# A change to a kernel

A Trainium2 kernel in raw Bass. Each change is traced through the code before it is run; then its result is given, and at the end why.

## The inputs

From the reference program:

~~~python
kernel_name = 'mk_flamingo_gated_d1_seqx_r4_356c52'
~~~

The reference program's inputs, by name, type and shape:

~~~text
x: float32 [32, 128, 512]
ctx_2048: float32 [32, 128, 512]
g_xattn: float32 [1]
g_ffn: float32 [1]
L0_xattn_q_w: float32 [512, 512]
L0_xattn_q_b: float32 [512]
L0_xattn_k_w: float32 [512, 512]
L0_xattn_k_b: float32 [512]
L0_xattn_v_w: float32 [512, 512]
L0_xattn_v_b: float32 [512]
L0_xattn_k_img_w: float32 [512, 512]
L0_xattn_k_img_b: float32 [512]
L0_xattn_v_img_w: float32 [512, 512]
L0_xattn_v_img_b: float32 [512]
L0_xattn_o_w: float32 [512, 512]
L0_xattn_o_b: float32 [512]
L0_xattn_norm_q_w: float32 [512]
L0_xattn_norm_k_w: float32 [512]
L0_xattn_norm_k_img_w: float32 [512]
L0_ffn_W_fc: float32 [2048, 512]
L0_ffn_W_proj: float32 [512, 2048]
~~~

## The kernel

This version passes the check below. Parts that the changes do not touch are left out, as marked.

~~~python
from contextlib import ExitStack
import concourse.bass as bass
from concourse import mybir
F32 = mybir.dt.float32
F16 = mybir.dt.float16
BF16 = mybir.dt.bfloat16
ALU = mybir.AluOpType
ACT = mybir.ActivationFunctionType
AX = mybir.AxisListType
P = 128
LN_EPS = 1e-5
QK_EPS = 1e-6
# ... lines 13 to 24 left out
def gated_cross_attention_kernel(nc, x, ctx_t, gains, wq_t, wk_t, wv_t, wo_t, q_b, k_b, o_b, norm_q, norm_k, v_b,
                                 w_fc_t, w_proj_t, out):
    NT = x.shape[0]
    D = x.shape[2]
    C = D // P
    HID = w_fc_t.shape[2]
    M = HID // P
    HD = 32
    H = D // HD
# ... lines 34 to 37 left out
    LAG = 4
    NU = HID * D // (P * 512)
    HALVES = 11
    TD = 3
    TABS = 4
    TAHEAD = 3
    PR = 3
    assert C == 4 and M == 4 * UP and H == 16 and NT % J == 0
    stack = ExitStack()
    with stack:
        def sb(name, shape, dt=F32):
            return stack.enter_context(nc.sbuf_tensor(name, shape, dt))
        def sem(name):
# ... lines 51 to 64 stand in the diff
        exp_bias = sb("exp_bias", [P, H])
        ones_col = sb("ones_col", [P, 1])
# ... lines 67 to 78 left out
        qb_sb = sb("qb_sb", [P, D])
        kb_sb = sb("kb_sb", [P, D])
        qk_norm = sb("qk_norm", [P, D])
        o_const = sb("o_const", [P, D])
        vb_col = sb("vb_col", [P, C])
# ... lines 84 to 128 left out
        qt = sb("qt", [P, 2, D], F16)
        kt = sb("kt", [P, 2, D], F16)
# ... lines 131 to 138 stand in the diff
        attn = pt[0][:, :, :].rearrange("p n k -> p (n k)").bitcast(F32)
        at_rows = sb("at_rows", [P, 2, D], F16)
# ... lines 141 to 157 left out
        big = sb("big", [P, 4 * C * 512])
        stage = [big[:, s * 2048:(s + 1) * 2048] for s in range(4)]
# ... lines 160 to 165 stand in the diff
        consts_ready = sem("consts_ready")
        zeros_ready, ident_ready = sem("zeros_ready"), sem("ident_ready")
        gain_in_ready, qb_in_ready, kb_in_ready, nq_in_ready, nk_in_ready, ob_in_ready, vb_in_ready = (
            sem(n) for n in ("gain_in_ready", "qb_in_ready", "kb_in_ready", "nq_in_ready", "nk_in_ready", "ob_in_ready",
                             "vb_in_ready"))
        stage_in = sems("stage_in", 4)
        w_top_spread, w_top_ready, w_scale_ready, w_hi_ready = (
            sem(n) for n in ("w_top_spread", "w_top_ready", "w_scale_ready", "w_hi_ready"))
# ... lines 174 to 181 left out
        tern_ready = sem("tern_ready")
# ... lines 183 to 194 left out
        qraw_ready, kraw_ready, qss_ready, kss_ready = (
            sem(n) for n in ("qraw_ready", "kraw_ready", "qss_ready", "kss_ready"))
        qms_ready, qrms_ready, kms_ready, krms_ready, kw_ready, qkn_ready = (
            sem(n) for n in ("qms_ready", "qrms_ready", "kms_ready", "krms_ready", "kw_ready", "qkn_ready"))
        qhi_ready, qlo_ready, khi_ready, klo_ready, vhi_ready, vlo_ready = (
            sem(n) for n in ("qhi_ready", "qlo_ready", "khi_ready", "klo_ready", "vhi_ready", "vlo_ready"))
        qt_in, kt_in = sem("qt_in"), sem("kt_in")
        s_done = sem("s_done")
        top_ready, bias_ready = sem("top_ready"), sem("bias_ready")
        pt_in = sems("pt_in", 4)
        attn_set = sem("attn_set")
# ... lines 206 to 211 stand in the diff
            sem(n) for n in ("xb_ready", "x1_ready", "ln2_ready", "ln2_rstd_ready", "x1n_ready", "ft_in", "fhi_ready",
                             "flo_ready"))
        up_done, relu_ready, hhi_ready, h_ready, hlo_ready, hh_ready, hsum_ready = (
            sem(n) for n in ("up_done", "relu_ready", "hhi_ready", "h_ready", "hlo_ready", "hh_ready", "hsum_ready"))
        hms_ready, hrms_ready, hgain_ready = (sem(n) for n in ("hms_ready", "hrms_ready", "hgain_ready"))
        hss_done = sem("hss_done")
        down_done, out_ready = (sem(n) for n in ("down_done", "out_ready"))
        block = stack.enter_context(nc.Block())
        def need(eng, s, n):
            if n > 0:
                eng.wait_ge(s, n)
# ... lines 223 to 235 left out
        def _(sp):
            def load_x(t, b):
                need(sp, x1_ready, t - 3)
                sp.dma_start(x_sb[b][:, :], x[bass.ds(t, 1), :, :]).then_inc(x_in[b], 16)
            def load_context(t, par):
                need(sp, clo_ready, t - 1)
                sp.dma_start(ctx_sb[par][:, :], ctx_t[bass.ds(t, 1), :, :]).then_inc(ctx_in[par], 16)
            def load_weight(s, w):
                sp.dma_start(stage[s], w).then_inc(stage_in[s], 16)
            def load_small(dst, src, done):
                sp.dma_start(dst[:, :], src).then_inc(done, 16)
# ... lines 247 to 261 left out
            def transpose_x(t):
                sp.wait_ge(xlo_ready, t + 1)
                sp.wait_ge(q_done, t)
                sp.dma_start_transpose(chunks(xt), flat(x_rows)).then_inc(xt_in, 16)
            def transpose_q(t):
                sp.wait_ge(qlo_ready, t + 1)
                need(sp, s_done, t)
                sp.dma_start_transpose(chunks(qt), flat(q_rows)).then_inc(qt_in, 16)
            def transpose_k(t):
                sp.wait_ge(klo_ready, t + 1)
                need(sp, s_done, t)
                sp.dma_start_transpose(chunks(kt), flat(k_rows)).then_inc(kt_in, 16)
            def transpose_x1(t):
                sp.wait_ge(flo_ready, t + 1)
                need(sp, up_done, 2 * UP * (t // 2 - 1))
                sp.dma_start_transpose(ft[t // 2 % 2][:, :, t % 2 * P:(t % 2 + 1) * P], flat(x1_rows)).then_inc(ft_in, 16)
# ... lines 278 to 289 left out
            def store(t, i):
                sp.wait_ge(out_ready, t + 1)
                sp.dma_start(out[bass.ds(t, 1), :, :], out_sb[i % 2][:, :]).then_inc(out_free[i % 2], 16)
# ... lines 293 to 301 left out
            def slot(t):
# ... lines 303 to 315 left out
                if t + 3 < NT:
                    load_x(t + 3, (t + 3) % 4)
                    load_context(t + 3, (t + 3) % 2)
                if t + 2 < NT:
# ... lines 320 to 417 stand in the diff
                slot(t)
            last_transposes()
# ... lines 420 to 424 left out
        def _(pe):
            def first_rows():
                pe.wait_ge(consts_ready, 5)
                pe.wait_ge(xn_ready, 1)
                for c in range(C):
                    last = nc.tensor.transpose(tr_a[:, c * P:(c + 1) * P], xn[:, c * P:(c + 1) * P], ident[:, :])
# ... lines 431 to 492 left out
            def ternary_pair(p, t=0):
# ... lines 494 to 499 left out
                if p < NU // 2:
                    need(pe, attn_ready, 2 * t - 1)
                    for k in range(8):
                        last = nc.tensor.matmul(fc_ps[:, 16 * p + 2 * k:16 * p + 2 * k + 2], abs_w[p % TABS][:, k * P:(k + 1) * P],
                                                group_mean[:, 0:P:GROUP], start=True, stop=True)
                    last.then_inc(fc_cols, 1)
            def ternary_half(n):
# ... lines 507 to 509 left out
            def scores(t):
                pe.wait_ge(qt_in, 16 * t + 16)
                pe.wait_ge(kt_in, 16 * t + 16)
                pe.wait_ge(qraw_ready, t + 1)
# ... lines 514 to 519 stand in the diff
                        for b in range(4):
                            row = slice(b * HD, (b + 1) * HD)
                            last = nc.tensor.matmul(score_ps[b][:, col], q[row, col], k[row, col], start=(n == 0),
                                                    stop=(n == 2))
                last.then_inc(s_done, 1)
            def values(t):
# ... lines 526 to 532 left out
                for b in range(4):
                    pe.wait_ge(pt_in[b], 16 * t + 16)
                    for u in range(4):
                        h = 4 * u + b
                        q = slice(u * P, (u + 1) * P)
                        dst = pv_ps[b // 2][:, b % 2, u, :]
# ... lines 539 to 544 stand in the diff
                    pe.wait_ge(w_lo_ready[3], 1)
                pe.wait_ge(ctx_top_ready, min(NT, t + 3))
# ... lines 547 to 555 left out
            def spread_fc_top():
                pe.wait_ge(fc_top_part, 1)
                spread(mix_ps, fc_top[:, :], fc_top_spread)
# ... lines 559 to 580 left out
            def next_values(t):
                pe.wait_ge(plo_ready, 4 * t + 3)
                project(v_ps, ct_hi, ct_lo, 2, v_done)
# ... lines 584 to 592 left out
            def slot(t):
# ... lines 594 to 604 left out
                if more:
                    next_keys(t)
# ... lines 607 to 613 stand in the diff
                    next_context(t)
                ffn_down(s + 1 - LAG, range(0, 4 if more else 16), mix_ps)
# ... lines 616 to 641 left out
            def last_piece(n):
                ffn_up(NG, n // UP, n % UP, score_ps[1 + n % 3], 3)
            spread_context(0, up_b)
# ... lines 645 to 748 stand in the diff
            for t in range(6, NT - 1):
# ... lines 750 to 768 left out
        def _(act):
            def copy_hi(dst, src, done, scale=1.0):
                nc.scalar.activation(dst, src, ACT.Copy, scale=scale).then_inc(done, 1)
            def x_hi_first():
                act.wait_ge(xt_done, 1)
                copy_hi(xt_hi, tr_a[:, :], xhi_ready)
# ... lines 775 to 870 left out
            def gains_of():
                act.wait_ge(gain_in_ready, 16)
                nc.scalar.activation(gain[:, :], gain_in[:, :], ACT.Tanh).then_inc(gain_ready, 1)
# ... lines 874 to 885 left out
            def attention_hi(t):
                act.wait_ge(attn_ready, 2 * t + 2)
                need(act, at_in, 16 * t)
                copy_hi(at_rows[:, 0, :], attn[:, :], ahi_ready)
            def key_squares(t):
# ... lines 891 to 896 stand in the diff
                more = not last_slot(t)
                halves((s - 1) // J, (s - 1) % J, 3)
# ... lines 899 to 918 left out
                if more:
                    k_hi(t + 1)
                    q_hi(t + 1)
# ... lines 922 to 927 stand in the diff
                halves(g, j, 2)
                squares(g, j, 1)
                relu(g, j, 3, up_ps)
                squares(g, j, 2)
            def closing_slot():
# ... lines 933 to 967 left out
                squares(g, 3, 2)
# ... lines 969 to 1165 stand in the diff
                slot(t)
# ... lines 1167 to 1173 left out
        def _(dve):
# ... lines 1175 to 1220 left out
            def x_lo(t):
                need(dve, xt_in, 16 * (t - 1))
                sub_lo(x_rows[:, 1, :], xn[:, :], x_rows[:, 0, :], xhi_ready, t + 1, xlo_ready)
# ... lines 1224 to 1295 left out
            def normed_lo(t):
                need(dve, ft_in, 16 * t)
                sub_lo(x1_rows[:, 1, :], x1n[:, :], x1_rows[:, 0, :], fhi_ready, t + 1, flo_ready)
# ... lines 1299 to 1322 left out
            def x1_stats(t, j):
# ... lines 1324 to 1326 left out
            def attention(t, i):
                inv = p_inv[:, 8 * i:8 * i + 8].rearrange("p (b u) -> p b u", u=4)
                dve.wait_ge(pv_done, 4 * t + 2 * i + 2)
                nc.vector.reciprocal(inv, pv_ps[i][:, :, :, HD]).then_inc(pinv_ready, 1)
                dve.wait_ge(pinv_ready, 2 * t + i + 1)
                need(dve, ahi_ready, t)
# ... lines 1333 to 1338 stand in the diff
                ins.then_inc(dve_step, 1)
# ... lines 1340 to 1344 left out
            def weight_scale(s, spread):
# ... lines 1346 to 1372 left out
            def next_rows(t):
                x_stats(t, t % 4, t // J + 1)
            def next_context(t):
                context_max(t, t % 2, t // 2 + 1)
# ... lines 1377 to 1387 left out
            def attention_lo(t):
                need(dve, at_in, 16 * t)
                sub_lo(at_rows[:, 1, :], attn[:, :], at_rows[:, 0, :], ahi_ready, t + 1, alo_ready)
            def score_tops(t):
                for b in range(4):
                    score_top(t, b)
# ... lines 1394 to 1396 left out
            def slot(t):
# ... lines 1398 to 1419 left out
                x1_stats(s, j)
# ... lines 1421 to 1428 stand in the diff
                if more:
# ... lines 1430 to 1453 left out
            def attention_constants():
                nc.vector.memset(v_hi[:, :, HD:HD + 1], 1.0).then_inc(attn_set, 1)
                nc.vector.memset(v_lo[:, :, HD:HD + 1], 0.0).then_inc(attn_set, 1)
# ... lines 1457 to 1473 left out
            def exp_scale_of():
# ... lines 1475 to 1477 left out
            def fc_top_of():
                dve.wait_ge(fc_cols, NU // 2)
                nc.vector.tensor_reduce(fc_top[:, :], fc_ps, AX.X, ALU.max).then_inc(fc_top_part, 1)
            def constants():
# ... lines 1482 to 1484 left out
                nc.vector.memset(group_mean[0:GROUP, 0:GROUP], 0.5 / GROUP).then_inc(consts_ready, 1)
# ... lines 1486 to 1727 stand in the diff
            hidden_mean_square(NG, 0)
# ... lines 1729 to 1734 left out
        def _(pool):
# ... lines 1736 to 1760 left out
            def q_norm(t):
                rms(t, q_ss, qss_ready, q_ms, qms_ready, QK_SCALE, q_rms, qrms_ready, qlo_ready)
# ... lines 1763 to 1768 left out
            def k_rms_of(t):
                rms(t, k_ss, kss_ready, k_ms, kms_ready, 1.0, k_rms, krms_ready, klo_ready)
# ... lines 1771 to 1799 left out
            def x1_norm(t, j):
                need(pool, flo_ready, t)
                norm_rows(t, x1[j][:, :], ln2_in, ln2_ready, ln2_rstd, ln2_rstd_ready, x1n[:, :], x1n_ready)
# ... lines 1803 to 1864 left out
            def norm_product():
                pool.wait_ge(nq_in_ready, 16)
                pool.wait_ge(nk_in_ready, 16)
                nc.gpsimd.tensor_tensor(qk_norm[:, :], qk_norm[:, :], nk_in[:, :], ALU.mult).then_inc(norms_ready, 1)
# ... lines 1869 to 1928 stand in the diff
            hidden_sum(1, 0, 2)
# ... lines 1930 to 1972 left out
~~~

## The check

Each version is built for the chip and then run in the instruction-level simulator with its race detector on. The run must end, and the outputs must be finite and agree with the reference within bounds. A version can fail by a data race, a semaphore race, a deadlock, NaN or inf, wrong values, a read of memory that it has not written, or a refusal by the build. The simulator fills memory that was never written with NaN and refuses most reads of bytes that still belong to an earlier tile.

## Change 1, to the kernel above

~~~diff
--- before.py
+++ after.py
@@ -51,14 +51,19 @@
             return stack.enter_context(nc.semaphore(name))
         def sems(name, n):
             return [sem(f"{name}{i}") for i in range(n)]
-        score_ps = [stack.enter_context(nc.psum_tensor(f"score_ps{i}", [P, 512], F32)) for i in range(4)]
+        score_pair = stack.enter_context(nc.psum_tensor("score_pair", [P, 1024], F32))
+        score_ps = [score_pair[:, 0:512], score_pair[:, 512:1024]]
+        score_ps += [stack.enter_context(nc.psum_tensor(f"score_ps{i}", [P, 512], F32)) for i in (2, 3)]
         k_ps, q_ps, v_ps = score_ps[0:3]
         up_pair = stack.enter_context(nc.psum_tensor("up_pair", [P, 1024], F32))
         up_ps, up_b = up_pair[:, 0:512], up_pair[:, 512:1024]
-        mix_ps, tr_a = (stack.enter_context(nc.psum_tensor(n, [P, 512], F32)) for n in ("mix_ps", "tr_a"))
+        mix_pair = stack.enter_context(nc.psum_tensor("mix_pair", [P, 1024], F32))
+        mix_ps, tr_a = mix_pair[:, 0:512], mix_pair[:, 512:1024]
         o_ps = tr_a
         fc_ps = mix_ps[:, 512 - 8 * NU:512]
         pv_ps = [bank[:, 0:8 * (HD + 1)].rearrange("p (b u d) -> p b u d", b=2, d=HD + 1) for bank in (mix_ps, tr_a)]
+        wide_ps = [pair[:, :].rearrange("p (b k) -> p b k", b=2)[:, :, 0:8 * (HD + 1)].rearrange("p b (u c) -> p b u c", u=4)
+                   for pair in (mix_pair, score_pair)]
         ident = sb("ident", [P, P])
         ident_b = sb("ident_b", [P, P], BF16)
         m_top = sb("m_top", [P, H])
@@ -131,8 +136,8 @@
         qt_hi, qt_lo = qt[:, 0, :], qt[:, 1, :]
         kt_hi, kt_lo = kt[:, 0, :], kt[:, 1, :]
         warm_rows = w_hi[0][:, 0, 0:384]
-        v_hi = sb("v_hi", [P, H, HD + 1], F16)
-        v_lo = sb("v_lo", [P, H, HD + 1], F16)
+        v_both = sb("v_both", [P, H, 2 * (HD + 1)], F16)
+        v_hi, v_lo = v_both[:, :, 0:HD + 1], v_both[:, :, HD + 1:2 * (HD + 1)]
         p_inv = sb("p_inv", [P, H])
         p_rows = [sb(f"p_rows{i}", [P, 2, 512], F16) for i in range(PR)]
         pt = [sb(f"pt{i}", [P, 2, 512], F16) for i in range(4)]
@@ -160,6 +165,7 @@
         ht_hi, ht_lo = ([big[:, o + 4096 * i:o + 4096 * i + 2048].bitcast(F16) for i in range(2)] for o in (0, 2048))
         abs_w = [sb(f"abs_w{i}", [P, 1024], BF16) for i in range(TABS)]
         t_scale = [out_sb[0][:, :].bitcast(BF16), sb("t_scale1", [P, 1024], BF16), out_sb[1][:, :].bitcast(BF16)]
+        pv_lo = t_scale[1][:, :].bitcast(F32).rearrange("p (i b u d) -> p i b u d", i=2, b=2, u=4)
         vb_wide = x1[0][:, :].rearrange("p (c k) -> p c k", c=C)
         ob_in = x1[1]
         nk_in = x1[2]
@@ -206,6 +212,7 @@
         exp_scale_ready = sem("exp_scale_ready")
         exp_ready, phi_ready, plo_ready, pv_done = (
             sem(n) for n in ("exp_ready", "phi_ready", "plo_ready", "pv_done"))
+        attn_sum, pv_lo_ready = sem("attn_sum"), sem("pv_lo_ready")
         pinv_ready, attn_ready, ahi_ready, alo_ready, at_in = (
             sem(n) for n in ("pinv_ready", "attn_ready", "ahi_ready", "alo_ready", "at_in"))
         xb_ready, x1_ready, ln2_ready, ln2_rstd_ready, x1n_ready, ft_in, fhi_ready, flo_ready = (
@@ -320,98 +327,98 @@
                     transpose_x(t + 2)
                 if s >= 0 and t >= 3:
                     transpose_x1(s)
+            load_x(0, 0)
+            load_weight(0, wq_t)
             load_context(0, 0)
-            load_weight(0, wq_t)
-            load_x(0, 0)
             load_weight(1, wk_t)
+            load_x(1, 1)
+            load_small(kb_sb, k_b, kb_in_ready)
+            load_small(nk_in, norm_k, nk_in_ready)
+            load_small(qb_sb, q_b, qb_in_ready)
+            load_weight(2, wv_t)
+            load_small(vb_col, v_b, vb_in_ready)
+            load_weight(3, wo_t)
+            load_small(qk_norm, norm_q, nq_in_ready)
+            load_ternary(0)
             load_small(gain_in, gains, gain_in_ready)
-            load_small(qk_norm, norm_q, nq_in_ready)
-            load_small(vb_col, v_b, vb_in_ready)
-            load_small(qb_sb, q_b, qb_in_ready)
-            load_small(nk_in, norm_k, nk_in_ready)
-            load_weight(2, wv_t)
+            load_x(2, 2)
+            load_ternary(1)
             load_context(1, 1)
-            load_weight(3, wo_t)
-            load_small(kb_sb, k_b, kb_in_ready)
-            load_x(1, 1)
-            load_ternary(0)
-            load_x(2, 2)
             load_context(2, 0)
+            transpose_q(0)
             load_x(3, 3)
+            transpose_k(0)
+            load_ternary(2)
             load_small(ob_in, o_b, ob_in_ready)
-            transpose_q(0)
-            transpose_k(0)
+            transpose_p(0, 0)
             transpose_x(1)
-            load_ternary(1)
-            load_ternary(2)
-            transpose_p(0, 0)
-            load_context(3, 1)
             transpose_p(0, 1)
+            transpose_p(0, 3)
             transpose_p(0, 2)
-            transpose_p(0, 3)
             transpose_k(1)
             transpose_q(1)
             transpose_at(0)
             transpose_x(2)
-            load_ternary(3)
             transpose_p(1, 0)
             load_x(4, 0)
             transpose_p(1, 1)
+            load_context(3, 1)
             transpose_p(1, 2)
             transpose_p(1, 3)
+            load_ternary(3)
             load_ternary(4)
+            transpose_q(2)
             transpose_k(2)
-            transpose_q(2)
             transpose_at(1)
+            load_context(4, 0)
+            transpose_x(3)
             transpose_x1(0)
+            transpose_p(2, 0)
+            load_context(5, 1)
+            transpose_p(2, 2)
+            transpose_p(2, 1)
             load_ternary(5)
-            transpose_x(3)
-            transpose_p(2, 0)
-            load_context(4, 0)
-            transpose_p(2, 1)
-            transpose_p(2, 2)
             transpose_p(2, 3)
             load_ternary(6)
+            load_x(5, 1)
             transpose_k(3)
             transpose_q(3)
+            transpose_x(4)
             transpose_at(2)
-            load_x(5, 1)
             transpose_x1(1)
-            transpose_x(4)
             transpose_p(3, 0)
-            load_context(5, 1)
             load_ternary(7)
+            load_x(6, 2)
+            load_context(6, 0)
             transpose_p(3, 1)
             transpose_p(3, 2)
             transpose_p(3, 3)
             transpose_k(4)
             transpose_q(4)
-            load_context(6, 0)
+            transpose_at(3)
             transpose_x(5)
-            transpose_at(3)
-            load_x(6, 2)
             transpose_p(4, 0)
             transpose_p(4, 1)
             transpose_p(4, 2)
+            load_x(7, 3)
             transpose_p(4, 3)
             transpose_x1(2)
+            transpose_x1(3)
+            transpose_k(5)
+            transpose_q(5)
             transpose_at(4)
             load_context(7, 1)
-            transpose_q(5)
-            transpose_k(5)
-            transpose_x1(3)
             transpose_x(6)
+            transpose_p(5, 0)
+            transpose_p(5, 1)
             load_context(8, 0)
-            transpose_p(5, 0)
-            load_x(7, 3)
             transpose_p(5, 2)
-            transpose_p(5, 1)
             transpose_p(5, 3)
             transpose_k(6)
             transpose_q(6)
-            store(0, 0)
             transpose_at(5)
             transpose_x1(4)
+            store(0, 0)
             transpose_x(7)
             load_x(8, 0)
             for t in range(6, NT - 1):
@@ -514,6 +521,7 @@
                 pe.wait_ge(kraw_ready, t + 1)
                 pe.wait_ge(vlo_ready, t + 1)
                 need(pe, plo_ready, 4 * t)
+                need(pe, attn_ready, 2 * t)
                 for u in range(4):
                     col = slice(u * P, (u + 1) * P)
                     for n, (q, k) in enumerate(((qt_hi, kt_hi), (qt_hi, kt_lo), (qt_lo, kt_hi))):
@@ -539,6 +547,22 @@
                         nc.tensor.matmul(dst, pt[b][:, 0, q], v_hi[:, h, :], start=True, stop=False)
                         nc.tensor.matmul(dst, pt[b][:, 0, q], v_lo[:, h, :], start=False, stop=False)
                         last = nc.tensor.matmul(dst, pt[b][:, 1, q], v_hi[:, h, :], start=False, stop=True)
+                    last.then_inc(pv_done, 1)
+            def wide_values(t):
+                need(pe, x1_ready, t)
+                need(pe, out_ready, t - LAG)
+                for b in range(4):
+                    pe.wait_ge(pt_in[b], 16 * t + 16)
+                    if b == 2:
+                        pe.wait_ge(kraw_ready, t + 2)
+                    if b == 3:
+                        pe.wait_ge(qraw_ready, t + 2)
+                    for u in range(4):
+                        h = 4 * u + b
+                        q = slice(u * P, (u + 1) * P)
+                        dst = wide_ps[b // 2][:, b % 2, u, :]
+                        nc.tensor.matmul(dst, pt[b][:, 0, q], v_both[:, h, :], start=True, stop=False)
+                        last = nc.tensor.matmul(dst[:, 0:HD + 1], pt[b][:, 1, q], v_hi[:, h, :], start=False, stop=True)
                     last.then_inc(pv_done, 1)
             def project_out(t):
                 if t == 0:
@@ -607,7 +631,7 @@
                     next_queries(t)
                     ffn_up(g, j, 1, up_ps)
                 ffn_up(g, j, 2, up_b)
-                values(t)
+                wide_values(t)
                 if more:
                     next_values(t)
                 if t + 2 < NT:
@@ -645,104 +669,104 @@
             spread_weight(0, up_b)
             first_rows()
             spread_weight(1, up_b)
+            warm(3)
             project_first(q_ps, xt_hi, xhi_ready, xt_lo, xlo_ready, 0, q_done)
             spread_weight(2, up_b)
+            warm(4)
+            warm(6)
             project_first(k_ps, ct_hi, chi_ready, ct_lo, clo_ready, 1, k_done)
+            spread_weight(3, up_ps)
             project_first(v_ps, ct_hi, chi_ready, ct_lo, clo_ready, 2, v_done)
-            spread_weight(3, up_ps)
             spread_context(1, up_ps[:, P:2 * P])
             ternary_pair(0)
+            ternary_pair(1)
+            scores(0)
             constant_row()
-            scores(0)
-            ternary_pair(1)
-            warm(3)
-            warm(4)
-            warm(6)
             next_keys(0)
             next_queries(0)
             next_values(0)
             values(0)
+            warm(5, 1)
             next_context(0)
             ternary_pair(2, 1)
             ternary_pair(3, 1)
             warm(5, 1)
+            warm(4, 1)
             scores(1)
-            warm(5, 1)
+            ternary_pair(4, 1)
             project_out(0)
-            warm(4, 1)
-            ternary_pair(4, 1)
             next_keys(1)
             next_queries(1)
             next_values(1)
             values(1)
+            next_context(1)
             ternary_pair(5, 2)
-            next_context(1)
             ternary_pair(6, 2)
             ternary_pair(7, 2)
             scores(2)
             project_out(1)
-            spread_fc_top()
             next_keys(2)
             next_queries(2)
             ternary_pair(8)
+            ternary_pair(9)
+            spread_fc_top()
             next_values(2)
-            ternary_pair(9)
             values(2)
             warm(5, 3)
             next_context(2)
+            ternary_pair(10)
             warm(6, 3)
-            ternary_pair(10)
+            warm(6, 3)
             scores(3)
+            warm(4, 3)
             project_out(2)
             ffn_up(0, 2, 0, up_ps, 1)
-            warm(6, 3)
             next_keys(3)
+            ffn_up(0, 2, 1, up_ps, 1)
             ternary_half(22)
-            ffn_up(0, 2, 1, up_ps, 1)
             next_queries(3)
+            next_values(3)
             ternary_half(23)
-            ffn_up(0, 2, 2, up_ps, 1)
-            warm(4, 3)
-            next_values(3)
             ternary_half(24)
             values(3)
-            ffn_up(0, 2, 3, up_ps, 1)
-            next_context(3)
+            ffn_up(0, 2, 2, up_ps, 1)
+            warm(6, 4)
             warm(6, 4)
             ternary_half(25)
-            ternary_half(26)
+            next_context(3)
+            ffn_up(0, 2, 3, up_ps, 1)
             scores(4)
             ffn_up(0, 3, 0, up_ps, 1)
-            warm(6, 4)
+            ternary_half(26)
+            warm(4, 4)
+            project_out(3)
             ternary_half(27)
-            project_out(3)
             ffn_up(0, 3, 1, up_ps, 1)
             next_keys(4)
-            warm(4, 4)
+            ternary_half(28)
             next_queries(4)
-            ternary_half(28)
+            next_values(4)
+            ternary_half(29)
             ffn_up(0, 3, 2, up_ps, 1)
-            ternary_half(29)
+            ternary_half(30)
             values(4)
-            next_values(4)
+            ternary_half(31)
+            ffn_down(0, range(0, 4), mix_ps)
             ffn_up(0, 3, 3, up_ps, 1)
-            ternary_half(30)
-            ffn_down(0, range(0, 4), mix_ps)
             next_context(4)
             ffn_down(0, range(4, 12), mix_ps)
-            ternary_half(31)
             scores(5)
             project_out(4)
+            square_sums(0)
             ffn_up(1, 0, 0, up_b)
-            square_sums(0)
             ffn_up(1, 0, 1, up_ps)
             next_keys(5)
             next_queries(5)
             ffn_down(0, range(12, 15), mix_ps)
             ffn_down(0, range(15, 16), mix_ps)
-            ffn_up(1, 0, 2, up_b)
             next_values(5)
             values(5)
+            ffn_up(1, 0, 2, up_b)
             ffn_up(1, 0, 3, up_ps)
             next_context(5)
             ffn_down(1, range(0, 4), mix_ps)
@@ -891,6 +915,12 @@
                 square_sum(t, k_raw, kraw_ready, k_ss, kss_ready, qss_ready, t)
             def query_squares(t):
                 square_sum(t, q_raw, qraw_ready, q_ss, qss_ready, kss_ready, t + 1)
+            def values_low(t, i):
+                act.wait_ge(pv_done, 4 * t + 2 * i + 2)
+                if t == 6:
+                    act.wait_ge(tern_ready, NU)
+                need(act, attn_sum, 2 * (t - 6))
+                nc.scalar.activation(pv_lo[:, i], wide_ps[i][:, :, :, HD + 1:2 * HD + 1], ACT.Copy).then_inc(pv_lo_ready, 1)
             def slot(t):
                 s = t - 1
                 g, j = s // J, s % J
@@ -922,6 +952,8 @@
                 normed_hi(s)
                 halves(g, j, 1)
                 relu(g, j, 2, up_b)
+                values_low(t, 0)
+                values_low(t, 1)
                 attention_hi(t)
                 if more:
                     v_hi_of(t + 1)
@@ -969,197 +1001,197 @@
                 halves(g, 3, 3)
                 squares(g, 3, 3)
             weight_sum(0)
+            x_hi_first()
             weight_hi(0)
-            x_hi_first()
-            gains_of()
             weight_hi(1)
             weight_sum(2)
             context_hi(0, 0)
+            weight_sum(3)
+            weight_hi(2)
+            ternary_abs(0)
             square_sum(0, q_raw, qraw_ready, q_ss, qss_ready, kss_ready, 0)
-            weight_hi(2)
-            weight_sum(3)
+            ternary_abs(1)
+            ternary_abs(2)
+            ternary_abs(3)
+            v_hi_of(0)
             square_sum(0, k_raw, kraw_ready, k_ss, kss_ready, qss_ready, 1)
-            ternary_abs(0)
             q_hi(0)
-            ternary_abs(1)
-            v_hi_of(0)
             k_hi(0)
+            ternary_sign(0)
+            gains_of()
+            x_hi(1)
             raw_scale(0)
-            x_hi(1)
-            ternary_sign(0)
+            raw_scale(1)
             context_hi(1, 1)
             weight_hi(3)
+            exps(0, 0)
+            probs_hi(0, 0)
+            exps(0, 1)
+            exps(0, 2)
+            probs_hi(0, 1)
+            probs_hi(0, 2)
+            exps(0, 3)
+            probs_hi(0, 3)
             ternary_sign(1)
-            exps(0, 0)
-            exps(0, 1)
-            probs_hi(0, 0)
-            probs_hi(0, 1)
-            raw_scale(1)
-            exps(0, 2)
-            exps(0, 3)
-            probs_hi(0, 2)
-            probs_hi(0, 3)
-            ternary_abs(2)
+            ternary_sign(2)
             key_squares(1)
-            ternary_sign(2)
             ternary_sign(3)
             ternary_sign(4)
             query_squares(1)
             k_hi(1)
             q_hi(1)
+            raw_scale(2)
             v_hi_of(1)
-            ternary_abs(3)
+            ternary_sign(5)
             attention_hi(0)
-            raw_scale(2)
-            ternary_sign(5)
             x_hi(2)
-            context_hi(2, 0)
             ternary_abs(4)
             raw_scale(3)
+            context_hi(2, 0)
             exps(1, 0)
             probs_hi(1, 0)
             exps(1, 1)
+            probs_hi(1, 1)
             exps(1, 2)
-            probs_hi(1, 1)
             probs_hi(1, 2)
             exps(1, 3)
-            ternary_abs(5)
             probs_hi(1, 3)
             key_squares(2)
+            normed_hi(0)
+            ternary_abs(5)
+            query_squares(2)
             raw_scale(4)
-            query_squares(2)
-            normed_hi(0)
+            x_hi(3)
+            v_hi_of(2)
+            q_hi(2)
             k_hi(2)
+            raw_scale(5)
             ternary_abs(6)
             ternary_abs(7)
-            q_hi(2)
-            raw_scale(5)
-            v_hi_of(2)
+            raw_scale(6)
             attention_hi(1)
-            raw_scale(6)
-            x_hi(3)
+            context_hi(3, 1)
             ternary_sign(6)
             ternary_sign(7)
-            context_hi(3, 1)
+            exps(2, 0)
+            exps(2, 1)
+            probs_hi(2, 0)
+            probs_hi(2, 1)
+            exps(2, 2)
+            exps(2, 3)
+            probs_hi(2, 2)
+            raw_scale(7)
+            ternary_abs(8)
+            probs_hi(2, 3)
             ternary_sign(8)
             ternary_sign(9)
-            exps(2, 0)
-            raw_scale(7)
-            probs_hi(2, 0)
-            exps(2, 1)
-            exps(2, 2)
-            probs_hi(2, 1)
-            probs_hi(2, 2)
-            exps(2, 3)
+            raw_scale(8)
+            ternary_abs(9)
             key_squares(3)
-            probs_hi(2, 3)
-            ternary_abs(8)
-            ternary_abs(9)
             query_squares(3)
+            normed_hi(1)
+            raw_scale(9)
             k_hi(3)
             q_hi(3)
-            raw_scale(8)
+            x_hi(4)
             ternary_abs(10)
+            attention_hi(2)
+            v_hi_of(3)
             ternary_sign(10)
-            normed_hi(1)
-            v_hi_of(3)
-            attention_hi(2)
-            raw_scale(9)
             ternary_sign(11)
+            ternary_sign(12)
+            ternary_abs(11)
+            context_hi(4, 0)
             raw_scale(10)
-            ternary_sign(12)
-            context_hi(4, 0)
-            x_hi(4)
             exps(3, 0)
             exps(3, 1)
             probs_hi(3, 0)
+            probs_hi(3, 1)
             exps(3, 2)
-            probs_hi(3, 1)
+            probs_hi(3, 2)
             relu(0, 2, 0, up_ps)
-            ternary_abs(11)
+            exps(3, 3)
+            x_hi(5)
+            probs_hi(3, 3)
             halves(0, 2, 0)
+            squares(0, 2, 0)
             ternary_abs(12)
-            probs_hi(3, 2)
             key_squares(4)
             relu(0, 2, 1, up_ps)
-            exps(3, 3)
-            probs_hi(3, 3)
             k_hi(4)
-            x_hi(5)
             query_squares(4)
-            squares(0, 2, 0)
+            ternary_sign(13)
+            q_hi(4)
+            v_hi_of(4)
+            normed_hi(2)
             relu(0, 2, 2, up_ps)
-            q_hi(4)
+            attention_hi(3)
             ternary_abs(13)
-            ternary_sign(13)
             halves(0, 2, 1)
-            v_hi_of(4)
-            attention_hi(3)
             halves(0, 2, 2)
+            squares(0, 2, 1)
             relu(0, 2, 3, up_ps)
-            squares(0, 2, 1)
             squares(0, 2, 2)
+            halves(0, 2, 3)
+            squares(0, 2, 3)
             context_hi(5, 1)
-            halves(0, 2, 3)
+            exps(4, 0)
+            relu(0, 3, 0, up_ps)
+            probs_hi(4, 0)
+            exps(4, 1)
+            exps(4, 2)
+            probs_hi(4, 1)
+            probs_hi(4, 2)
             ternary_abs(14)
-            relu(0, 3, 0, up_ps)
-            exps(4, 0)
-            exps(4, 1)
-            probs_hi(4, 0)
             halves(0, 3, 0)
-            probs_hi(4, 1)
-            exps(4, 2)
-            probs_hi(4, 2)
+            squares(0, 3, 0)
             exps(4, 3)
             probs_hi(4, 3)
-            normed_hi(2)
             relu(0, 3, 1, up_ps)
+            key_squares(5)
             halves(0, 3, 1)
-            key_squares(5)
+            squares(0, 3, 1)
+            ternary_abs(15)
+            relu(0, 3, 2, up_ps)
             query_squares(5)
-            squares(0, 2, 3)
-            squares(0, 3, 0)
-            relu(0, 3, 2, up_ps)
+            normed_hi(3)
+            ternary_sign(14)
+            v_hi_of(5)
+            k_hi(5)
+            q_hi(5)
             attention_hi(4)
-            x_hi(6)
-            ternary_abs(15)
-            q_hi(5)
-            k_hi(5)
-            normed_hi(3)
-            v_hi_of(5)
-            squares(0, 3, 1)
+            halves(0, 3, 2)
             relu(0, 3, 3, up_ps)
-            ternary_sign(14)
-            halves(0, 3, 2)
             halves(0, 3, 3)
-            ternary_sign(15)
             squares(0, 3, 2)
             squares(0, 3, 3)
+            x_hi(6)
+            ternary_sign(15)
             context_hi(6, 0)
             exps(5, 0)
             exps(5, 1)
             probs_hi(5, 0)
             probs_hi(5, 1)
+            relu(1, 0, 0, up_b)
+            halves(1, 0, 0)
             exps(5, 2)
+            x_hi(7)
             probs_hi(5, 2)
-            relu(1, 0, 0, up_b)
             exps(5, 3)
+            probs_hi(5, 3)
             relu(1, 0, 1, up_ps)
-            halves(1, 0, 0)
-            probs_hi(5, 3)
             key_squares(6)
             query_squares(6)
             k_hi(6)
+            halves(1, 0, 1)
             q_hi(6)
-            relu(1, 0, 2, up_b)
-            halves(1, 0, 1)
-            halves(1, 0, 2)
-            v_hi_of(6)
-            normed_hi(4)
-            attention_hi(5)
-            x_hi(7)
             squares(1, 0, 0)
             squares(1, 0, 1)
+            v_hi_of(6)
+            relu(1, 0, 2, up_b)
+            normed_hi(4)
+            halves(1, 0, 2)
+            attention_hi(5)
             relu(1, 0, 3, up_ps)
             squares(1, 0, 2)
             for t in range(6, NT - 1):
@@ -1333,6 +1365,20 @@
                 nc.vector.tensor_tensor(attn[:, :].rearrange("p (u i b d) -> p i b u d", u=4, i=2, b=2)[:, i],
                                         pv_ps[i][:, :, :, 0:HD], inv.unsqueeze(3).to_broadcast([P, 2, 4, HD]),
                                         ALU.mult).then_inc(attn_ready, 1)
+            def wide_attention(t, i):
+                inv = p_inv[:, 8 * i:8 * i + 8].rearrange("p (b u) -> p b u", u=4)
+                rows = attn[:, :].rearrange("p (u i b d) -> p i b u d", u=4, i=2, b=2)[:, i]
+                dve.wait_ge(pv_done, 4 * t + 2 * i + 2)
+                nc.vector.reciprocal(inv, wide_ps[i][:, :, :, HD]).then_inc(pinv_ready, 1)
+                need(dve, ahi_ready, t)
+                dve.wait_ge(pv_lo_ready, 2 * (t - 6) + i + 1)
+                nc.vector.tensor_tensor(rows, wide_ps[i][:, :, :, 0:HD],
+                                        pv_lo[:, i],
+                                        ALU.add).then_inc(attn_sum, 1)
+                dve.wait_ge(pinv_ready, 2 * t + i + 1)
+                dve.wait_ge(attn_sum, 2 * (t - 6) + i + 1)
+                nc.vector.tensor_tensor(rows, rows, inv.unsqueeze(3).to_broadcast([P, 2, 4, HD]),
+                                        ALU.mult).then_inc(attn_ready, 1)
             step = [0]
             def chain(ins):
                 step[0] += 1
@@ -1421,8 +1467,8 @@
                 if more:
                     k_lo(t + 1)
                     q_lo(t + 1)
-                attention(t, 0)
-                attention(t, 1)
+                wide_attention(t, 0)
+                wide_attention(t, 1)
                 if t + 2 < NT:
                     context_top(t + 2)
                 attention_lo(t)
@@ -1486,242 +1532,242 @@
                 nc.vector.memset(group_mean[GROUP:P, GROUP:P], 0.5 / GROUP).then_inc(consts_ready, 1)
                 nc.vector.memset(tmp_c[:, 0:1], 0.0).then_inc(out_free[0], 16)
                 nc.vector.memset(tmp_c[:, 1:2], 0.0).then_inc(out_free[1], 16)
+            constants()
+            x_stats(0, 0, 1)
+            attention_constants()
             context_max(0, 0, 1)
-            constants()
             context_top(0, up_b)
-            attention_constants()
-            x_stats(0, 0, 1)
             weight_scale(0, up_b)
             weight_max(1)
             x_lo_first()
             weight_scale(1, up_b)
             key_unscale()
+            weight_lo(0)
+            context_scale(0, 0)
+            weight_lo(1)
+            weight_scale(2, up_b)
+            context_lo(0, 0)
             query_unscale()
-            context_scale(0, 0)
-            weight_lo(0)
-            weight_lo(1)
             q_out(0)
-            context_lo(0, 0)
-            weight_scale(2, up_b)
             norm_top()
+            weight_lo(2)
             k_out(0)
-            weight_lo(2)
-            value_bias()
             context_max(1, 1, 1)
             x_stats(1, 1, 1)
             weight_scale(3, up_ps)
+            value_bias()
+            q_lo(0)
             context_top(1, up_ps[:, P:2 * P])
-            q_lo(0)
+            v_lo_of(0)
+            k_lo(0)
             output_constants()
-            exp_scale_of()
-            k_lo(0)
             context_scale(1, 1)
             ternary_clip(0)
+            exp_scale_of()
+            ternary_mask(0)
+            ternary_signed(0)
+            next_context(2)
+            context_lo(1, 1)
+            ternary_final(0)
+            score_tops(0)
+            probs_lo(0, 0)
             x_lo(1)
             next_rows(2)
-            v_lo_of(0)
-            context_lo(1, 1)
-            ternary_mask(0)
-            score_tops(0)
             constant_row()
-            probs_lo(0, 0)
-            next_context(2)
-            ternary_signed(0)
-            ternary_clip(1)
-            ternary_final(0)
-            ternary_mask(1)
             probs_lo(0, 1)
-            k_out(1)
             probs_lo(0, 2)
             probs_lo(0, 3)
+            ternary_clip(1)
+            k_out(1)
             weight_lo(3)
             q_out(1)
             next_rows(3)
             attention(0, 0)
+            attention(0, 1)
             k_lo(1)
-            attention(0, 1)
+            ternary_mask(1)
             q_lo(1)
             context_top(2)
+            ternary_signed(1)
+            ternary_clip(2)
             v_lo_of(1)
+            ternary_mask(2)
+            attention_lo(0)
             context_scale(2, 2)
-            attention_lo(0)
-            ternary_clip(2)
-            ternary_signed(1)
-            ternary_signed(2)
-            ternary_mask(2)
             x_lo(2)
+            ternary_clip(3)
             score_tops(1)
             context_lo(2, 0)
             probs_lo(1, 0)
             x1_out(0, 0)
-            ternary_clip(3)
+            probs_lo(1, 1)
             x1_stats(0, 0)
-            probs_lo(1, 1)
+            probs_lo(1, 2)
             ternary_final(1)
+            k_out(2)
+            probs_lo(1, 3)
+            ternary_signed(2)
+            q_out(2)
+            ternary_mask(3)
+            next_context(3)
+            ternary_signed(3)
             ternary_final(2)
-            k_out(2)
-            probs_lo(1, 2)
-            next_context(3)
-            probs_lo(1, 3)
-            q_out(2)
-            ternary_signed(3)
-            ternary_mask(3)
+            attention(1, 0)
+            attention(1, 1)
             ternary_final(3)
+            q_lo(2)
             ternary_clip(4)
-            attention(1, 0)
+            k_lo(2)
+            context_top(3)
             normed_lo(0)
-            ternary_mask(4)
-            ternary_signed(4)
-            k_lo(2)
-            attention(1, 1)
-            q_lo(2)
-            v_lo_of(2)
-            context_top(3)
-            next_rows(4)
-            attention_lo(1)
             context_scale(3, 0)
             ternary_clip(5)
+            v_lo_of(2)
+            ternary_mask(4)
+            ternary_mask(5)
+            ternary_signed(4)
+            attention_lo(1)
+            context_lo(3, 1)
+            score_tops(2)
             x_lo(3)
-            ternary_mask(5)
-            ternary_final(4)
-            score_tops(2)
-            ternary_signed(5)
-            fc_top_of()
-            context_lo(3, 1)
             probs_lo(2, 0)
             ternary_clip(6)
+            ternary_signed(5)
+            probs_lo(2, 1)
+            ternary_signed(6)
+            fc_top_of()
+            ternary_final(4)
             ternary_final(5)
+            probs_lo(2, 2)
+            ternary_mask(6)
+            x1_out(1, 1)
+            ternary_final(6)
+            x1_stats(1, 1)
             ternary_clip(7)
-            ternary_signed(6)
-            ternary_mask(6)
-            probs_lo(2, 1)
+            q_out(3)
             k_out(3)
-            ternary_final(6)
-            x1_out(1, 1)
-            probs_lo(2, 2)
+            ternary_mask(7)
             probs_lo(2, 3)
-            q_out(3)
+            next_context(4)
+            next_rows(4)
+            ffn_scales()
+            k_lo(3)
+            attention(2, 0)
             ternary_signed(7)
-            x1_stats(1, 1)
-            k_lo(3)
-            ternary_mask(7)
+            attention(2, 1)
             q_lo(3)
-            ffn_scales()
-            attention(2, 0)
-            attention(2, 1)
-            next_context(4)
+            context_top(4)
+            x_lo(4)
+            attention_lo(2)
+            v_lo_of(3)
+            context_scale(4, 1)
+            ternary_final(7)
+            next_rows(5)
+            normed_lo(1)
+            score_tops(3)
             ternary_clip(8)
-            v_lo_of(3)
-            context_top(4)
-            attention_lo(2)
-            ternary_final(7)
-            ternary_signed(8)
-            context_scale(4, 1)
-            normed_lo(1)
-            ternary_clip(9)
-            ternary_clip(10)
-            score_tops(3)
-            x_lo(4)
             context_lo(4, 0)
             probs_lo(3, 0)
+            ternary_signed(8)
+            next_context(5)
+            ternary_clip(9)
+            x1_out(2, 2)
+            ternary_clip(10)
+            probs_lo(3, 1)
             ternary_mask(8)
+            ternary_signed(9)
+            probs_lo(3, 2)
+            ternary_final(8)
+            k_out(4)
+            x1_stats(2, 2)
+            probs_lo(3, 3)
             ternary_mask(9)
-            ternary_final(8)
-            ternary_signed(9)
-            ternary_signed(10)
-            probs_lo(3, 1)
-            k_out(4)
+            ternary_half(22)
+            q_out(4)
+            ternary_half(23)
             ternary_mask(10)
             ternary_final(9)
+            k_lo(4)
+            attention(3, 0)
+            ternary_signed(10)
+            attention(3, 1)
+            q_lo(4)
+            v_lo_of(4)
             ternary_final(10)
-            ternary_half(22)
-            next_rows(5)
-            probs_lo(3, 2)
-            q_out(4)
-            ternary_half(23)
-            probs_lo(3, 3)
-            x1_out(2, 2)
-            next_context(5)
-            k_lo(4)
+            ternary_half(24)
             x_lo(5)
-            ternary_mask(11)
+            attention_lo(3)
+            context_top(5)
+            normed_lo(2)
             ternary_signed(11)
-            q_lo(4)
-            attention(3, 0)
-            attention(3, 1)
-            ternary_half(24)
-            v_lo_of(4)
-            attention_lo(3)
+            next_context(6)
+            context_scale(5, 2)
             ternary_half(25)
-            context_top(5)
-            context_scale(5, 2)
-            x1_stats(2, 2)
+            score_tops(4)
             ternary_half(26)
             context_lo(5, 1)
-            score_tops(4)
+            ternary_half(27)
+            ternary_signed(12)
+            probs_lo(4, 0)
+            ternary_mask(11)
+            probs_lo(4, 1)
+            ternary_final(11)
+            ternary_signed(13)
+            probs_lo(4, 2)
             ternary_mask(12)
-            probs_lo(4, 0)
             x1_out(3, 3)
-            ternary_half(27)
-            probs_lo(4, 1)
+            ternary_half(28)
+            k_out(5)
+            probs_lo(4, 3)
+            x1_stats(3, 3)
+            ternary_final(12)
+            q_out(5)
+            ternary_half(29)
             next_rows(6)
-            k_out(5)
-            probs_lo(4, 2)
-            x1_stats(3, 3)
-            probs_lo(4, 3)
-            normed_lo(2)
-            ternary_half(28)
-            ternary_mask(13)
-            q_out(5)
+            ternary_half(30)
             attention(4, 0)
             attention(4, 1)
-            ternary_final(11)
+            normed_lo(3)
+            ternary_mask(13)
+            k_lo(5)
+            q_lo(5)
+            ternary_final(13)
             attention_lo(4)
-            next_context(6)
-            ternary_half(29)
-            x_lo(6)
-            q_lo(5)
-            ternary_signed(12)
-            k_lo(5)
-            ternary_signed(13)
-            ternary_final(12)
-            ternary_final(13)
-            normed_lo(3)
             v_lo_of(5)
-            ternary_half(30)
+            next_rows(7)
             context_top(6)
             context_scale(6, 0)
             ternary_half(31)
             score_tops(5)
             hidden_mean_square(1, 0)
+            x_lo(6)
             context_lo(6, 0)
             probs_lo(5, 0)
+            probs_lo(5, 1)
             ternary_mask(14)
-            ternary_mask(15)
             ternary_signed(14)
-            probs_lo(5, 1)
-            probs_lo(5, 2)
             ternary_signed(15)
             ternary_final(14)
+            ternary_mask(15)
+            probs_lo(5, 2)
+            k_out(6)
             ternary_final(15)
-            k_out(6)
             probs_lo(5, 3)
             q_out(6)
-            next_context(7)
             ffn_out(1, 0, mix_ps)
-            next_rows(7)
-            k_lo(6)
+            x_lo(7)
             x1_out(4, 0)
             x1_stats(4, 0)
+            k_lo(6)
             q_lo(6)
+            next_context(7)
             attention(5, 0)
             attention(5, 1)
             v_lo_of(6)
+            context_top(7)
+            context_scale(7, 1)
             attention_lo(5)
-            x_lo(7)
-            context_top(7)
             normed_lo(4)
-            context_scale(7, 1)
             for t in range(6, NT - 1):
                 slot(t)
             closing_slot()
@@ -1869,60 +1915,60 @@
             identity()
             x_norm(0, 0)
             norm_product()
+            k_weight(0)
             q_norm(0)
-            k_weight(0)
             k_rms_of(0)
             x_norm(1, 1)
             x_norm(2, 2)
             rows_plus_constant(0, 0)
+            k_weight(1)
+            k_rms_of(1)
+            q_norm(1)
+            x_norm(3, 3)
             rows_plus_constant(1, 1)
             rows_plus_constant(2, 2)
-            k_rms_of(1)
-            k_weight(1)
-            q_norm(1)
             x1_norm(0, 0)
-            k_weight(2)
             k_rms_of(2)
             q_norm(2)
-            x_norm(3, 3)
+            k_weight(2)
+            x1_norm(1, 1)
             k_weight(3)
             k_rms_of(3)
-            q_norm(3)
-            x1_norm(1, 1)
             rows_plus_constant(3, 3)
             x_norm(4, 0)
+            q_norm(3)
+            x_norm(5, 1)
+            rows_plus_constant(4, 0)
+            rows_plus_constant(5, 1)
+            hidden_lo(0, 2, 0)
             k_weight(4)
             k_rms_of(4)
-            x_norm(5, 1)
-            hidden_lo(0, 2, 0)
+            x1_norm(2, 2)
             q_norm(4)
-            rows_plus_constant(4, 0)
+            hidden_sum(0, 2, 1)
             hidden_lo(0, 2, 1)
-            rows_plus_constant(5, 1)
             hidden_lo(0, 2, 2)
-            x1_norm(2, 2)
-            hidden_sum(0, 2, 1)
+            hidden_sum(0, 2, 2)
+            hidden_sum(0, 2, 3)
+            hidden_sum(0, 3, 0)
             hidden_lo(0, 2, 3)
             hidden_lo(0, 3, 0)
-            hidden_sum(0, 2, 2)
-            x_norm(6, 2)
-            k_weight(5)
+            hidden_lo(0, 3, 1)
             x1_norm(3, 3)
             k_rms_of(5)
-            hidden_lo(0, 3, 1)
+            k_weight(5)
             q_norm(5)
-            hidden_sum(0, 2, 3)
-            hidden_sum(0, 3, 0)
+            x_norm(6, 2)
+            hidden_lo(0, 3, 2)
             hidden_sum(0, 3, 1)
             hidden_sum(0, 3, 2)
             hidden_sum(0, 3, 3)
+            hidden_lo(0, 3, 3)
+            x_norm(7, 3)
             hidden_gain(1, 0)
-            hidden_lo(0, 3, 2)
-            hidden_lo(0, 3, 3)
             k_weight(6)
             k_rms_of(6)
             q_norm(6)
-            x_norm(7, 3)
             x1_norm(4, 0)
             hidden_lo(1, 0, 0)
             hidden_sum(1, 0, 1)
~~~

### Trace

1. Hunks in order.
- PSUM: `score_ps[0:2]` become halves of `score_pair`. `mix_ps` and `tr_a` become halves of `mix_pair`. `wide_ps` views both pairs.
- SBUF: `v_hi` and `v_lo` become slices of `v_both` [128,16,66] F16. `pv_lo` aliases `t_scale[1]`.
- Semaphores: `attn_sum` and `pv_lo_ready` are new.
- SP: the prologue is reordered.
- PE: `scores` gains `need(pe, attn_ready, 2 * t)`. `wide_values` is new and replaces `values` in `slot`. The prologue is reordered.
- ACT: `values_low` is new and called twice in `slot`. The prologue is reordered.
- DVE: `wide_attention` is new in `slot`. The prologue is reordered.
- Pool: the prologue is reordered.

2. PSUM space and shapes. Banks: `score_pair` 2, `score_ps2` and `score_ps3` 2, `up_pair` 2, `mix_pair` 2, total 8 of 8. In `wide_ps`, each half keeps columns 0:264 = 4 × 66, so one matmul writes 66 columns inside one bank. `wide_ps[0]` covers `mix_ps` (b=0) and `tr_a` (b=1). `wide_ps[1]` covers `score_ps[0]` = `k_ps` (b=2) and `score_ps[1]` = `q_ps` (b=3). Shapes fit.

3. Accumulation. Does `start=True` for u=1 spoil u=0 in the same bank? It clears the bank's bits, not its data, and the u=0 group has already issued its second matmul. For each u, the first matmul sets bits on 66 columns; the second adds p_lo·v_hi on columns 0:33. Columns 33:66 hold p_hi·v_lo; the matmul with `stop` does not write them. `last_mm` has no observable hardware effect according to the Trainium skill's PSUM page, so the data is complete once `pv_done` fires.

4. Arithmetic. `wide_attention` adds columns 0:32 and `pv_lo`, copied from columns 33:65. That is p_hi·v_hi + p_lo·v_hi + p_hi·v_lo, the three terms of `values`. The denominator is column 32; the low part of the ones column is 0.0, so omitting column 65 loses nothing. `attention_constants` still writes both columns through the slices.

5. `pv_lo` bytes. 1024 BF16 = 512 F32 = 2·2·4·32, which fits. Could the ternary weights still use `t_scale[1]`? At t=6 ACT waits `tern_ready` for NU = 16, and units 0 to 15 have a `ternary_final` in the DVE prologue ahead of slot 6. The increment line is left out. Rewriting at t=7 waits `attn_sum` 2, both sums of row 6; at t=8 it waits 4. Reading row t, half i, waits `pv_lo_ready` 2(t-6)+i+1, which matches ACT's order of increments.

6. Operand legality. The add takes one PSUM input and one SBUF input; the multiply is all SBUF. The VectorE limit of one PSUM tensor is kept. Patterns are partition plus three free dimensions. `attn_sum` is waited on between the add and the multiply, and `pinv_ready` before `inv` is used, so both same-engine dependencies are closed.

7. `attn` aliases `pt[0]`. The add follows `pv_done` 4t+2, after the b=0 matmuls. `need(dve, ahi_ready, t)` protects ACT's previous read.

8. Are `k_ps` and `q_ps` free when `wide_values` writes them? For t=6, b=2 waits `kraw_ready` 8 and b=3 waits `qraw_ready` 8. `k_out(7)` and `q_out(7)` supply them, following `next_keys(6)` and `next_queries(6)` earlier on PE. DVE `slot` has `k_lo(t + 1)` before `wide_attention`, so there is no cycle. Afterwards only `v_ps` (`score_ps[2]`) is projected before `scores(7)`, which waits `attn_ready` 14. That follows both DVE reads and, through `pv_lo_ready`, ACT's.

9. Last trip: would `kraw_ready` NT+1 be demanded? The loop is `range(6, NT - 1)`, so its last row is NT-2 and asks for NT, which exists. The closing row's lines are left out and unchanged; `values` and `attention` remain defined.

10. `mix_ps` and `tr_a` before row t. `x1_ready` t covers the read of `o_ps`. The context spread's reader was already required by `ctx_top_ready` in `project_out(t-1)`. `out_ready` t-4 covers tile t-5, the last `ffn_down` before this point. After row t, `mix_ps` is free at `attn_ready` 2t+1 as before, and `tr_a` is free sooner than before. The waits in `next_context` and `ffn_down` are left out, but the release moments do not get later.

11. ACT against DVE in one bank. After `pv_done` 4t+2i+2, ACT copies `wide_ps[i]` while DVE may run `reciprocal` on it, and nothing orders the two. The bytes are only read, so there is no data hazard. The Trainium skill's PSUM page counts reads against reads as collisions too. Whether the race detector does is not shown. This is the main open risk.

12. Semaphore and slot deadlock. ACT reaches `values_low` after `relu(g, j, 2, up_b)`; PE issues that `ffn_up` before `wide_values`. `attention_hi` comes after both copies. No cycle.

13. Prologue, SP. `load_ternary(2)` holds units 4 and 5, if eight loads serve 16 units, and stands before `transpose_p(0, 0)`. Thus PE's `ternary_pair(4, 1)` after `scores(1)` is fed. Load 3 precedes `transpose_q(2)`, ahead of pairs 6 and 7 being needed by `scores(2)`. `load_context(5, 1)` after `transpose_p(2, 0)` needs `clo_ready` 4; `context_lo(3, 1)` precedes `probs_lo(2, 0)`. `load_x(6, 2)` needs `x1_ready` 3; `x1_out(2, 2)` precedes `probs_lo(3, 1)`. `load_x(7, 3)` needs 4; `x1_out(3, 3)` precedes `probs_lo(4, 3)`.

14. Prologue, others. `x_hi(7)` needs `x_norm(7, 3)` and the transpose of row 6; `x_lo(6)` precedes `probs_lo(5, 0)`, and SP has `transpose_x(6)` before `transpose_p(5, 0)`. `transpose_x1(3)` before `transpose_k(5)` needs `normed_lo(3)`, which precedes `k_lo(5)`. The new wait in `scores(5)` wants `attn_ready` 10, from `attention(4, 1)`, ahead of `score_tops(5)`. `transpose_p(0, 3)` before `transpose_p(0, 2)` reuses the first of three row buffers, already sent by `transpose_p(0, 0)`. No cycle was found among printed lines.

15. Weighing. Step 11 is the riskiest access. Its bytes are only read; the writer is closed by `act.wait_ge(pv_done, ...)`, and the next writer of `score_pair` by `need(pe, attn_ready, 2 * t)`. The forecast is a pass, with a bank conflict between ACT and DVE reads as the likeliest failure if that is checked.

Verdict before the run: it passes the check (chance of passing: 69 in 100).

### Result

The version failed with a data race.

~~~text
PsumBankConflict: PSUM bank conflict (core 0): Activation READ(mix_pair) and the earlier DVE READ(mix_pair) both use PSUM bank 6, partitions 0-31, and nothing orders them: the earlier instruction is DVE instruction #413 and engine Activation is only synchronized with DVE instructions through #410.
Prior Instruction I-14594 : DVE Reciprocal wait:S[pv_done]>=26 out=[dt.float32@p_inv_set:[[16, 128], [1, 8]]] in=[dt.float32@mix_pair_set+32:[[1024, 128], [512, 2], [66, 4]]]  update:S[pinv_ready]++1
Current Instruction I-10574 : ACT Activation wait:S[tern_ready]>=16 out=[dt.float32@t_scale1_set:[[512, 128], [1, 256]]] in=[dt.float32@mix_pair_set+33:[[1024, 128], [512, 2], [66, 4], [1, 32]], 0, 1, 0] func=ActivationFunctionType.Copy  update:S[pv_lo_ready]++1
~~~

## Trying a fix

Step 11 found this: the pair is `values_low(6, 0)` on ACT and the reciprocal, DVE #413, both released by `pv_done` 26 and both reading `mix_pair`, bank 6. ACT knows DVE only through #410. The same pair recurs on `score_pair` for i=1; `pv_lo_ready` must precede both reciprocals.

~~~diff
--- before.py
+++ after.py
@@ -1370,7 +1370,7 @@
                 rows = attn[:, :].rearrange("p (u i b d) -> p i b u d", u=4, i=2, b=2)[:, i]
                 dve.wait_ge(pv_done, 4 * t + 2 * i + 2)
+                dve.wait_ge(pv_lo_ready, 2 * (t - 6) + i + 1)
                 nc.vector.reciprocal(inv, wide_ps[i][:, :, :, HD]).then_inc(pinv_ready, 1)
                 need(dve, ahi_ready, t)
-                dve.wait_ge(pv_lo_ready, 2 * (t - 6) + i + 1)
                 nc.vector.tensor_tensor(rows, wide_ps[i][:, :, :, 0:HD],
                                         pv_lo[:, i],
~~~

Every DVE read of `wide_ps[i]` now follows ACT's copy of that half, for both halves and all rows. The wait only moves up one instruction, past a reciprocal that ACT's copy does not depend on, so no cycle or count is added. Later ACT copies follow DVE's reads through PE's waits. What remains is a second fault hidden behind the first, likely in the left-out closing or `next_context` lines. Chance of passing: 84 in 100.

The patched version passed the check.

The run confirms that the reciprocal and ACT's copy no longer meet in a bank, and it shows no further fault; the patched version was not run on a chip. The patch cures the fault. It makes the reciprocal wait until ACT's copy of that half ends. The rule forbids only the overlap, so a wait for `pinv_ready` before the copy in `values_low` would order the pair the other way round; that version was not run. The reordered prologues were not tested alone.

## Why change 1 failed

The Trainium skill's PSUM page decides it: two engines may not access one bank × quadrant at once, reads against reads included. Before the change, `attention` on DVE was the reader of these sums, so `pv_done` sufficed. No chip run was made. The page measured overlapping ScalarE and VectorE reads as `PSUM_COLLISION` on 20/20 executes, mostly with wrong data, so overlap here would harm a chip run.

The trace in hindsight. Step 11 found the exact pair, then discounted it with "The bytes are only read, so there is no data hazard" and "Whether the race detector does is not shown", and step 15 forecast a pass. The check runs with a race detector, and the PSUM page that step 11 cited counts reads against reads as collisions. Setting `dve.wait_ge(pv_done, 4 * t + 2 * i + 2)` beside the identical `act.wait_ge` in `values_low`, with `pv_lo_ready` awaited only below the reciprocal, settled it before the run.

The `pv_done` wait that step 15 names and PE's `attn_ready` waits do close the copy against PE's writes, but they do not order it against the other reader.

Step 3's "the u=0 group has already issued its second matmul" holds, since the groups follow one another on PE. Step 13's statement that `load_ternary(2)` stands before `transpose_p(0, 0)` agrees with the diff.

To carry over. When a change makes two engines access one PSUM bank and quadrant, reads included, look for waits that order the two accesses, directly or through another engine. A shared wait on the matmul's semaphore does not order two readers, and disjoint columns or read-only use do not excuse the overlap.
